# A change to a kernel

A Trainium2 kernel in Tile for eight cores. Each change is traced through the code before it is run; then its result is given, and at the end why.

## The inputs

From the reference program:

~~~python
kernel_name = 'mk_cond_seq_d1_seqx_r4_b30a02'
~~~

The reference program's inputs, by name, type and shape, before any split over the cores:

~~~text
x: bfloat16 [2, 1024, 256]
cond_1024: bfloat16 [2, 256]
L0_cond_norm1_w: bfloat16 [256]
L0_cond_film1_w: bfloat16 [256, 512]
L0_cond_film1_b: bfloat16 [512]
L0_cond_q_w: bfloat16 [256, 256]
L0_cond_q_b: bfloat16 [256]
L0_cond_k_w: bfloat16 [256, 256]
L0_cond_k_b: bfloat16 [256]
L0_cond_v_w: bfloat16 [256, 256]
L0_cond_v_b: bfloat16 [256]
L0_cond_proj_w: bfloat16 [256, 256]
L0_cond_proj_b: bfloat16 [256]
L0_cond_norm2_w: bfloat16 [256]
L0_cond_film2_w: bfloat16 [256, 512]
L0_cond_film2_b: bfloat16 [512]
L0_cond_mlp_w1: bfloat16 [256, 1024]
L0_cond_mlp_b1: bfloat16 [1024]
L0_cond_mlp_w2: bfloat16 [1024, 256]
L0_cond_mlp_b2: bfloat16 [256]
~~~

## The kernel

This version passes the check below.

~~~python
from concourse import bass, mybir
from concourse.libnrt import (
    PhysicalAddress,
    get_dma_mask_from_physical,
    logical_to_physical_core_id,
)
from concourse.masks import make_identity
F32 = mybir.dt.float32
BF16 = mybir.dt.bfloat16
ACT = mybir.ActivationFunctionType
ALU = mybir.AluOpType
AX = mybir.AxisListType
ENG = mybir.EngineType
PRE = "L0_cond_"
def input_shard_spec():
    return {"x": ("core_a", None, None), "cond_1024": ("core_a", None)}
def kernel(tc, ins, outs):
    nc = tc.nc
    out = outs[0]
    x = ins["x"]
    w = {k[len(PRE):]: v for k, v in ins.items() if k.startswith(PRE)}
    cond = ins["cond_1024"]
    with (
        tc.sbuf_pool(name="const", bufs=1) as cp,
        tc.sbuf_pool(name="junk", bufs=6) as jp,
        tc.psum_pool(name="pss", bufs=3) as pss,
        tc.psum_pool(name="psu", bufs=2) as psu,
        tc.psum_pool(name="psm", bufs=3) as psm,
        tc.manual_schedule(),
    ):
        every = cp.tile([128, 2, 7, 256], BF16, name="every")
        groups = [list(range(8))]
        condr = cp.tile([2, 128], BF16, name="condr")
        vecA = cp.tile([6, 128], BF16, name="vecA")
        qbr = cp.tile([2, 128], BF16, name="qbr")
        vecB = cp.tile([16, 128], BF16, name="vecB")
        rowb = cp.tile([128, 2, 256], BF16, name="rowb")
        xr = cp.tile([128, 8, 256], BF16, name="xr")
        own = xr
        wt = {}
        for name, cols in (("q_w", 256), ("k_w", 256), ("v_w", 256), ("proj_w", 256),
                           ("film1_w", 512), ("film2_w", 512), ("mlp_w1", 1024)):
            wt[name] = cp.tile([128, 2, cols], BF16, name=name)
        w2 = cp.tile([128, 8, 256], BF16, name="w2")
        def rows(ap, n):
            return ap[:].rearrange("(r c) -> r c", r=n)
        def wload(eng, name):
            eng.dma_start(out=wt[name][:], in_=w[name][:, :].rearrange("(k p) c -> p k c", p=128))
        wload(nc.scalar, "q_w")
        wload(nc.scalar, "k_w")
        nc.scalar.dma_start(out=condr[:], in_=cond[0, :].rearrange("(r c) -> r c", r=2))
        def film1(eng, half):
            eng.dma_start(out=wt["film1_w"][:, :, half * 256:(half + 1) * 256],
                          in_=w["film1_w"][:, half * 256:(half + 1) * 256].rearrange("(k p) c -> p k c", p=128))
        film1(nc.scalar, 0)
        nc.scalar.preload_act_table_set("natural_log_exp_and_others")
        pid = nc.sync.partition_id()
        for c in range(4):
            nc.sync.dma_start(
                out=xr[:, 2 * c:2 * c + 2, :],
                in_=x[0, bass.ds(((pid + c) % 4) * 256, 256), :].rearrange("(p t) d -> p t d", t=2),
            )
            if c == 1:
                film1(nc.sync, 1)
        wload(nc.sync, "v_w")
        wload(nc.sync, "proj_w")
        wload(nc.sync, "film2_w")
        wload(nc.sync, "mlp_w1")
        nc.sync.dma_start(out=w2[:], in_=w["mlp_w2"][:, :].rearrange("(k p) c -> p k c", p=128))
        wz = cp.tile([128, 512], BF16, name="wz")
        nc.vector.memset(wz[:], 0.0)
        ident = cp.tile([128, 128], BF16, name="ident")
        make_identity(nc, ident[:])
        onec = cp.tile([128, 1], BF16, name="onec")
        nc.vector.memset(onec[:], 1.0)
        epsb = cp.tile([128, 1], F32, name="epsb")
        nc.vector.memset(epsb[:], 1e-6)
        nc.gpsimd.dma_start(out=vecA[2:6, :], in_=rows(w["film1_b"], 4))
        nc.gpsimd.dma_start(out=vecA[0:2, :], in_=rows(w["norm1_w"], 2))
        nc.gpsimd.dma_start(out=qbr[:], in_=rows(w["q_b"], 2))
        def filler(pool, tag):
            p = pool.tile([128, 512], F32, name="wp", tag=tag)
            def fill(n, cols=128):
                for _ in range(n):
                    nc.tensor.matmul(p[:, :cols], lhsT=wz[:, :128], rhs=wz[:, :cols], start=True, stop=True)
            return fill
        with tc.collective(replica_groups=groups, shared_outs=[every[:]], sems=8) as cc:
            nc.gpsimd.dma_start(out=vecB[0:2, :], in_=rows(w["v_b"], 2))
            nc.gpsimd.dma_start(out=vecB[2:4, :], in_=rows(w["norm2_w"], 2))
            nc.gpsimd.dma_start(out=vecB[4:8, :], in_=rows(w["film2_b"], 4))
            nc.gpsimd.dma_start(out=vecB[8:16, :], in_=rows(w["mlp_b1"], 8))
            nc.gpsimd.dma_start(out=rowb[:, 0, :], in_=w["proj_b"][:].partition_broadcast(128))
            nc.gpsimd.dma_start(out=rowb[:, 1, :], in_=w["mlp_b2"][:].partition_broadcast(128))
            mhalf = cp.tile([128, 1], F32, name="mhalf")
            nc.gpsimd.memset(mhalf[:], -0.5)
            def transpose(dst_ps, src):
                nc.tensor.transpose(dst_ps, src, ident[: src.shape[0], : src.shape[0]])
            def columns(src, n, name):
                p = psm.tile([128, n], BF16, name="colp", tag="m")
                transpose(p[:], src[:])
                c = cp.tile([128, n], F32, name=name)
                nc.vector.tensor_copy(c[:], p[:])
                return c
            def wT(name, engine, pool=psm, tag="m"):
                p = pool.tile([128, 2, 256], BF16, name="wtp", tag=tag)
                for k in range(2):
                    for j in range(2):
                        transpose(p[:, k, j * 128:(j + 1) * 128], wt[name][:, j, k * 128:(k + 1) * 128])
                t = cp.tile([128, 2, 256], BF16, name=name + "T")
                engine(t[:], p[:])
                return t
            def merge(l, r, p, d):
                for j in range(2):
                    nc.tensor.matmul(p, lhsT=l[:, j, d * 128:(d + 1) * 128], rhs=r[:, j, :],
                                     start=(j == 0), stop=(j == 1))
            def film_mm(fw, condc, fps=None, cols=range(4)):
                if fps is None:
                    fps = psm.tile([128, 4], F32, name="fps", tag="m")
                for c in cols:
                    for k in range(2):
                        nc.tensor.matmul(fps[:, c:c + 1], lhsT=fw[:, k, c * 128:(c + 1) * 128],
                                         rhs=condc[:, k:k + 1], start=(k == 0), stop=(k == 1))
                return fps
            def film(fps, bias, nw, tag):
                ss = cp.tile([128, 4], F32, name="fss" + tag)
                nc.vector.tensor_tensor(out=ss[:], in0=fps[:], in1=bias, op=ALU.add)
                a = cp.tile([128, 2], F32, name="a" + tag)
                nc.vector.scalar_tensor_tensor(out=a[:], in0=ss[:, 0:2], scalar=1.0, in1=nw,
                                               op0=ALU.add, op1=ALU.mult)
                return a, ss[:, 2:4]
            def matvec(lhs, rhs):
                p = psm.tile([128, 2], F32, name="cps", tag="m")
                for m in range(2):
                    for k in range(2):
                        nc.tensor.matmul(p[:, m:m + 1], lhsT=lhs[:, k, m * 128:(m + 1) * 128],
                                         rhs=rhs[:, k:k + 1], start=(k == 0), stop=(k == 1))
                return p
            def sumsq_dve(dst, src, start=0.0):
                j = jp.tile([128, 256], BF16, name="jd", tag="jd")
                nc.vector.tensor_tensor_reduce(out=j[:], in0=src, in1=src, scale=1.0, scalar=start,
                                               op0=ALU.mult, op1=ALU.add, accum_out=dst)
            def sumsq_act(dst, src):
                j = jp.tile([128, 256], BF16, name="ja", tag="ja")
                nc.scalar.activation(out=j[:], in_=src, func=ACT.Square, accum_out=dst)
            def ln_ms(dst, ss):
                nc.scalar.activation(out=dst, in_=ss, func=ACT.Ln, scale=1.0 / 256, bias=epsb[:])
            def rstd_act(dst, lnv, ss):
                ln_ms(lnv, ss)
                nc.scalar.activation(out=dst, in_=lnv, func=ACT.Exp, scale=-0.5)
            xT = cp.tile([128, 2, 8, 128], BF16, name="xT")
            xn = cp.tile([128, 8, 256], BF16, name="xn")
            ssq = cp.tile([128, 8], F32, name="ssq")
            lnv = cp.tile([128, 8], F32, name="lnv")
            rr = cp.tile([128, 8], F32, name="rr")
            def scale_dve(t):
                nc.vector.tensor_scalar(xn[:, t, :], xr[:, t, :], rr[:, t:t + 1], None, op0=ALU.mult)
            def scale_act(t):
                nc.scalar.activation(out=xn[:, t, :], in_=xr[:, t, :], func=ACT.Copy, scale=rr[:, t:t + 1])
            def rstd_keys(c):
                rstd_act(rr[:, 2 * c:2 * c + 2], lnv[:, 2 * c:2 * c + 2], ssq[:, 2 * c:2 * c + 2])
            def xtrans_mm(c):
                p = psm.tile([128, 2, 2, 128], BF16, name="xtp", tag="m")
                for t in range(2):
                    for d in range(2):
                        transpose(p[:, d, t, :], xn[:, 2 * c + t, d * 128:(d + 1) * 128])
                return p
            def xtrans(c, copy):
                p = xtrans_mm(c)
                copy(xT[:, :, 2 * c:2 * c + 2, :], p[:])
            fill = filler(psu, "u")
            fill(5, 512)
            wqT = wT("q_w", nc.vector.tensor_copy)
            sumsq_act(ssq[:, 0:1], xr[:, 0, :])
            sumsq_dve(ssq[:, 1:2], xr[:, 1, :])
            rstd_keys(0)
            cps = psm.tile([128, 2], BF16, name="condp", tag="m")
            transpose(cps[:], condr[:])
            condc = cp.tile([128, 2], BF16, name="condc")
            nc.vector.tensor_copy(condc[:], cps[:])
            wkT = wT("k_w", nc.vector.tensor_copy)
            vcA = columns(vecA, 6, "vcA")
            fill(5)
            gp = [pss.tile([128, 256], F32, name="gps", tag="s") for d in range(2)]
            fps1 = film_mm(wt["film1_w"], condc, cols=(0, 1))
            merge(wqT, wkT, gp[0][:], 0)
            ssa = cp.tile([128, 2], F32, name="ssa")
            nc.vector.tensor_tensor(out=ssa[:], in0=fps1[:, 0:2], in1=vcA[:, 2:4], op=ALU.add)
            a1 = cp.tile([128, 2], F32, name="a1")
            nc.vector.scalar_tensor_tensor(out=a1[:], in0=ssa[:], scalar=1.0, in1=vcA[:, 0:2],
                                           op0=ALU.add, op1=ALU.mult)
            fps1s = psm.tile([128, 4], F32, name="fps", tag="m")
            film_mm(wt["film1_w"], condc, fps1s, (2, 3))
            merge(wqT, wkT, gp[1][:], 1)
            qbc_ps = psm.tile([128, 2], BF16, name="qbp", tag="m")
            transpose(qbc_ps[:], qbr[:])
            sumsq_act(ssq[:, 2:3], xr[:, 2, :])
            for t in range(2):
                scale_dve(t)
            G = cp.tile([128, 2, 256], BF16, name="G")
            nc.scalar.activation(out=G[:, 0, :], in_=gp[0][:], func=ACT.Copy, scale=a1[:, 0:1])
            s1 = cp.tile([128, 2], F32, name="s1")
            nc.vector.tensor_tensor(out=s1[:], in0=fps1s[:, 2:4], in1=vcA[:, 4:6], op=ALU.add)
            s1b = cp.tile([128, 2], BF16, name="s1b")
            nc.vector.tensor_copy(s1b[:], s1[:])
            qbc = cp.tile([128, 2], F32, name="qbc")
            nc.vector.tensor_copy(qbc[:], qbc_ps[:])
            nc.vector.tensor_scalar(G[:, 1, :], gp[1][:], a1[:, 1:2], None, op0=ALU.mult)
            sumsq_act(ssq[:, 3:4], xr[:, 3, :])
            rstd_keys(1)
            p_x0 = xtrans_mm(0)
            cqp = matvec(wt["q_w"], s1b)
            nc.vector.tensor_copy(xT[:, :, 0:2, :], p_x0[:])
            cq = cp.tile([128, 2], BF16, name="cq")
            nc.vector.tensor_tensor(out=cq[:], in0=cqp[:], in1=qbc[:], op=ALU.add)
            a1s = cp.tile([128, 2], F32, name="a1s")
            nc.vector.tensor_scalar(a1s[:], a1[:], 1.0 / 16, None, op0=ALU.mult)
            fill(6)
            PT = cp.tile([128, 2, 256], BF16, name="PT")
            pps = []
            for e in range(2):
                p = pss.tile([128, 256], F32, name="ptp", tag="s")
                for d in range(2):
                    nc.tensor.matmul(p[:], lhsT=G[:, d, e * 128:(e + 1) * 128], rhs=xT[:, d, 0:2, :],
                                     start=(d == 0), stop=(d == 1))
                pps.append(p)
                if e == 0:
                    gk = matvec(wkT, cq)
            for t in (5, 7):
                sumsq_act(ssq[:, t:t + 1], xr[:, t, :])
            nc.gpsimd.tensor_scalar(xn[:, 3, :], xr[:, 3, :], rr[:, 3:4], None, op0=ALU.mult)
            scale_dve(2)
            sumsq_dve(ssq[:, 6:7], xr[:, 6, :])
            sumsq_dve(ssq[:, 4:5], xr[:, 4, :])
            gcol = cp.tile([128, 2], F32, name="gcol")
            nc.vector.tensor_tensor(out=gcol[:], in0=gk[:], in1=a1s[:], op=ALU.mult)
            nc.scalar.activation(out=PT[:, 0, :], in_=pps[0][:], func=ACT.Identity,
                                 scale=a1s[:, 0:1], bias=gcol[:, 0:1])
            nc.vector.tensor_scalar(PT[:, 1, :], pps[1][:], a1s[:, 1:2], gcol[:, 1:2],
                                    op0=ALU.mult, op1=ALU.add)
            p_wvT = psu.tile([128, 2, 256], BF16, name="wtp", tag="u")
            for k in range(2):
                for j in range(2):
                    transpose(p_wvT[:, k, j * 128:(j + 1) * 128], wt["v_w"][:, j, k * 128:(k + 1) * 128])
            cvp = matvec(wt["v_w"], s1b)
            fill(4)
            xtrans(1, nc.vector.tensor_copy)
            rstd_act(rr[:, 4:8], lnv[:, 4:8], ssq[:, 4:8])
            xres = cp.tile([128, 2, 256], F32, name="xres")
            ownb = cp.tile([128, 2, 256], F32, name="ownb")
            AT = cp.tile([128, 2, 8, 128], BF16, name="AT")
            def score_tile():
                return pss.tile([128, 4, 128], F32, name="sp", tag="s")
            def scores(p, t, h, js=range(4)):
                for j in js:
                    for e in range(2):
                        nc.tensor.matmul(p[:, j, :], lhsT=xT[:, e, 4 * h + j, :], rhs=PT[:, e, t * 128:(t + 1) * 128],
                                         start=(j == 0 and e == 0), stop=(e == 1), skip_group_check=True)
            def exps(p, t, h):
                nc.scalar.activation(out=AT[:, t, 4 * h:4 * h + 4, :], in_=p[:], func=ACT.Exp)
            ups = [None, None]
            def values(t, h, js=None):
                if h == 0:
                    ups[t] = psu.tile([128, 256], F32, name="ups", tag="u")
                p = ups[t]
                for j in js or range(4 * h, 4 * h + 4):
                    for e in range(2):
                        nc.tensor.matmul(p[:, e * 128:(e + 1) * 128], lhsT=xn[:, j, e * 128:(e + 1) * 128], rhs=AT[:, t, j, :],
                                         start=(j == 0 and e == 0), stop=(j == 7), skip_group_check=True)
            def row_sums(t):
                for j in range(8):
                    nc.tensor.matmul(lps[:, t:t + 1], lhsT=AT[:, t, j, :], rhs=onec[:],
                                     start=(t == 0 and j == 0), stop=(j == 7), skip_group_check=True)
            s00 = score_tile()
            scores(s00, 0, 0, range(2))
            vcB = columns(vecB, 16, "vcB")
            scores(s00, 0, 0, range(2, 4))
            scale_dve(4)
            scale_act(5)
            scale_dve(6)
            scale_act(7)
            exps(s00, 0, 0)
            s10 = score_tile()
            scores(s10, 1, 0, range(2))
            cv = cp.tile([128, 2], F32, name="cv")
            nc.vector.tensor_tensor(out=cv[:], in0=cvp[:], in1=vcB[:, 0:2], op=ALU.add)
            cvb = cp.tile([128, 2, 128], BF16, name="cvb")
            nc.gpsimd.tensor_copy(cvb[:], cv[:].unsqueeze(2).to_broadcast([128, 2, 128]))
            for t in range(2):
                nc.gpsimd.tensor_tensor(out=ownb[:, t, :], in0=own[:, t, :], in1=rowb[:, 0, :], op=ALU.add)
            wvT = cp.tile([128, 2, 256], BF16, name="v_wT")
            nc.vector.tensor_copy(wvT[:], p_wvT[:])
            xtrans(2, nc.vector.tensor_copy)
            scores(s10, 1, 0, range(2, 3))
            xtrans(3, nc.vector.tensor_copy)
            wvp = cp.tile([128, 2, 256], BF16, name="wvp")
            def merge_values(d):
                p = psm.tile([128, 256], F32, name="wvpp", tag="m")
                merge(wvT, wt["proj_w"], p[:], d)
                nc.vector.tensor_scalar(wvp[:, d, :], p[:], a1[:, d:d + 1], None, op0=ALU.mult)
            merge_values(0)
            s01 = score_tile()
            scores(s01, 0, 1)
            exps(s01, 0, 1)
            values(0, 0)
            scores(s10, 1, 0, range(3, 4))
            exps(s10, 1, 0)
            fps2 = film_mm(wt["film2_w"], condc)
            merge_values(1)
            a2, s2 = film(fps2, vcB[:, 4:8], vcB[:, 2:4], "2")
            a2r = cp.tile([128, 2], F32, name="a2r")
            nc.vector.tensor_scalar(a2r[:], a2[:], 16.0, None, op0=ALU.mult)
            s11 = score_tile()
            values(0, 1)
            lps = psm.tile([128, 4], F32, name="lps", tag="m")
            row_sums(0)
            cyp = psm.tile([128, 256], F32, name="cyp", tag="m")
            for k in range(2):
                nc.tensor.matmul(cyp[:], lhsT=cvb[:, k, :], rhs=wt["proj_w"][:, k, :], start=(k == 0), stop=(k == 1))
            scores(s11, 1, 1, range(2))
            UT = cp.tile([128, 2, 2, 128], BF16, name="UT")
            rL = cp.tile([128, 2], F32, name="rL")
            x1 = cp.tile([128, 2, 256], F32, name="x1")
            h2T = cp.tile([128, 2, 2, 128], BF16, name="h2T")
            ss2 = cp.tile([128, 2], F32, name="ss2")
            r2 = cp.tile([128, 2], F32, name="r2")
            x1b = cp.tile([128, 2, 256], BF16, name="x1b")
            diag = cp.tile([128, 2, 128], BF16, name="diag")
            g = cp.tile([128, 8, 2, 128], BF16, name="g")
            res = cp.tile([128, 2, 256], BF16, name="res")
            x1p = cp.tile([128, 2, 256], F32, name="x1p")
            def collect(t):
                nc.vector.tensor_copy(UT[:, t], ups[t][:].rearrange("p (a b) -> p a b", a=2))
            def project(t, p):
                for e in range(2):
                    nc.tensor.matmul(p[:, 0:256], lhsT=UT[:, t, e, :], rhs=wvp[:, e, :], start=(e == 0), stop=(e == 1))
            def add_constant(t):
                nc.vector.tensor_tensor(out=xres[:, t, :], in0=cyp[:], in1=ownb[:, t, :], op=ALU.add)
            def add_residual(t, p):
                nc.vector.scalar_tensor_tensor(out=x1[:, t, :], in0=p[:, 0:256], scalar=rL[:, t:t + 1], in1=xres[:, t, :],
                                               op0=ALU.mult, op1=ALU.add)
            def residual(t, p):
                add_residual(t, p)
                sumsq_dve(ss2[:, t:t + 1], x1[:, t, :], 256e-6)
                nc.gpsimd.tensor_tensor(out=r2[:, t:t + 1], in0=ss2[:, t:t + 1], in1=mhalf[:], op=ALU.pow)
            def residual_out(t):
                nc.gpsimd.tensor_tensor(out=x1p[:, t, :], in0=x1[:, t, :], in1=rowb[:, 1, :], op=ALU.add)
            def norm2_copy(t):
                nc.vector.tensor_copy(x1b[:, t, :], x1[:, t, :])
            def norm2_diag(t):
                nc.vector.tensor_scalar(diag[:, t, :], ident[:], r2[:, t:t + 1], None, op0=ALU.mult)
            def norm2(t):
                ps = []
                for d in range(2):
                    p = psm.tile([128, 128], F32, name="x2p", tag="m")
                    nc.tensor.matmul(p[:], lhsT=x1b[:, t, d * 128:(d + 1) * 128], rhs=diag[:, t, :], start=True, stop=True)
                    ps.append(p)
                nc.vector.tensor_scalar(h2T[:, 0, t, :], ps[0][:], a2r[:, 0:1], s2[:, 0:1], op0=ALU.mult, op1=ALU.add)
                nc.scalar.activation(out=h2T[:, 1, t, :], in_=ps[1][:], func=ACT.Identity,
                                     scale=a2r[:, 1:2], bias=s2[:, 1:2])
            def up_bias(i):
                p = pss.tile([128, 4, 128], F32, name="m1p", tag="s")
                nc.scalar.activation(out=p[:], in_=vcB[:, 8 + 4 * i:12 + 4 * i].unsqueeze(2).to_broadcast([128, 4, 128]),
                                     func=ACT.Copy)
                return p
            def up(t, i, p):
                for j in range(4):
                    for d in range(2):
                        c = (i * 4 + j) * 128
                        nc.tensor.matmul(p[:, j, :], lhsT=wt["mlp_w1"][:, d, c:c + 128], rhs=h2T[:, d, t, :],
                                         start=False, stop=(d == 1), skip_group_check=True)
                nc.scalar.activation(out=g[:, 4 * i:4 * i + 4, t, :], in_=p[:], func=ACT.Gelu)
            def down(t, p, js, start, stop):
                for k, j in enumerate(js):
                    nc.tensor.matmul(p[:, 0:256], lhsT=g[:, j, t, :], rhs=w2[:, j, :],
                                     start=start and k == 0, stop=stop and k == len(js) - 1)
            def finish(t, p):
                nc.vector.tensor_tensor(out=res[:, t, :], in0=p[:, 0:256], in1=x1p[:, t, :], op=ALU.add)
            good = cp.tile([128, 2, 2], BF16, name="good")
            count = cp.tile([1, 1], mybir.dt.int32, name="count")
            def redo():
                nc.scalar.preload_act_table_set("natural_log_exp_and_others")
                A = cp.tile([128, 2, 8, 128], BF16, name="A")
                mx = cp.tile([128, 2, 8], F32, name="mx")
                ST = cp.tile([128, 8, 128], F32, name="ST")
                mrow = cp.tile([1, 8, 128], BF16, name="mrow")
                nm = cp.tile([128, 2], F32, name="nm")
                L2 = cp.tile([128, 2, 2], F32, name="L2")
                lnL = cp.tile([128, 2], F32, name="lnL")
                ln2 = cp.tile([128, 1], F32, name="ln2")
                sc = cp.tile([128, 256], F32, name="sc")
                eps256 = cp.tile([128, 1], F32, name="eps256")
                nc.gpsimd.memset(eps256[:], 256e-6)
                room = [psu.tile([128, 512], F32, name="room", tag="u") for h in range(2)]
                def copy(dst, src):
                    nc.scalar.activation(out=dst, in_=src, func=ACT.Copy)
                for t in range(2):
                    for h, p in enumerate(room):
                        p4 = p[:].rearrange("p (a b) -> p a b", a=4)
                        scores(p4, t, h)
                        copy(ST[:, 4 * h:4 * h + 4, :], p4)
                    nc.gpsimd.tensor_reduce(out=mrow[:], in_=ST[:], axis=AX.C, op=ALU.max)
                    for j in range(8):
                        nc.tensor.matmul(room[0][:, j:j + 1], lhsT=mrow[:, j, :], rhs=onec[0:1, :],
                                         start=(j == 0), stop=True, skip_group_check=True)
                    copy(mx[:, t, :], room[0][:, 0:8])
                    for j in range(1, 8):
                        nc.gpsimd.tensor_scalar(mx[:, t, 0:1], mx[:, t, 0:1], mx[:, t, j:j + 1], None, op0=ALU.max)
                    nc.gpsimd.tensor_scalar(nm[:, t:t + 1], mx[:, t, 0:1], -1.0, None, op0=ALU.mult)
                    for h, p in enumerate(room):
                        for e in range(2):
                            nc.tensor.matmul(p[:], lhsT=PT[:, e, t * 128:(t + 1) * 128],
                                             rhs=xT[:, e, 4 * h:4 * h + 4, :], start=(e == 0), stop=(e == 1))
                    for h, p in enumerate(room):
                        nc.scalar.activation(out=A[:, t, 4 * h:4 * h + 4, :], in_=p[:].rearrange("p (a b) -> p a b", a=4),
                                             func=ACT.Exp, bias=nm[:, t:t + 1], accum_out=L2[:, t, h:h + 1])
                    nc.scalar.activation(out=lnL[:, t:t + 1], in_=L2[:, t, 0:1], func=ACT.Ln, bias=L2[:, t, 1:2])
                    nc.scalar.activation(out=rL[:, t:t + 1], in_=lnL[:, t:t + 1], func=ACT.Exp, scale=-1.0)
                    for h, p in enumerate(room):
                        for j in range(4):
                            nc.tensor.matmul(p[:, j * 128:(j + 1) * 128], lhsT=A[:, t, 4 * h + j, :], rhs=ident[:],
                                             start=(j == 0), stop=True, skip_group_check=True)
                        copy(AT[:, t, 4 * h:4 * h + 4, :], p[:].rearrange("p (a b) -> p a b", a=4))
                    for j in range(8):
                        for e in range(2):
                            nc.tensor.matmul(room[0][:, e * 128:(e + 1) * 128], lhsT=xn[:, j, e * 128:(e + 1) * 128],
                                             rhs=AT[:, t, j, :], start=(j == 0 and e == 0), stop=(j == 7), skip_group_check=True)
                    copy(UT[:, t], room[0][:, 0:256].rearrange("p (a b) -> p a b", a=2))
                project(0, room[1])
                nc.scalar.activation(out=sc[:], in_=room[1][:, 0:256], func=ACT.Copy, scale=rL[:, 0:1])
                nc.gpsimd.tensor_tensor(out=x1[:, 0, :], in0=sc[:], in1=xres[:, 0, :], op=ALU.add)
                sumsq_act(ss2[:, 0:1], x1[:, 0, :])
                nc.scalar.activation(out=ln2[:], in_=ss2[:, 0:1], func=ACT.Ln, bias=eps256[:])
                nc.scalar.activation(out=r2[:, 0:1], in_=ln2[:], func=ACT.Exp, scale=-0.5)
                nc.scalar.preload_act_table_set("gelu_and_others")
                copy(x1b[:, 0, :], x1[:, 0, :])
                nc.scalar.activation(out=diag[:, 0, :], in_=ident[:], func=ACT.Copy, scale=r2[:, 0:1])
                for d, p in enumerate(room):
                    nc.tensor.matmul(p[:, 0:128], lhsT=x1b[:, 0, d * 128:(d + 1) * 128], rhs=diag[:, 0, :], start=True, stop=True)
                    nc.scalar.activation(out=h2T[:, d, 0, :], in_=p[:, 0:128], func=ACT.Identity,
                                         scale=a2r[:, d:d + 1], bias=s2[:, d:d + 1])
            def inverse(t):
                nc.vector.reciprocal(rL[:, t:t + 1], lps[:, t:t + 1])
            collect(0)
            inverse(0)
            u00 = up_bias(0)
            u01 = up_bias(1)
            y0 = psm.tile([128, 256], F32, name="yp", tag="m")
            project(0, y0)
            scores(s11, 1, 1, range(2, 4))
            exps(s11, 1, 1)
            nc.scalar.preload_act_table_set("gelu_and_others")
            add_constant(0)
            residual(0, y0)
            norm2_copy(0)
            values(1, 0)
            row_sums(1)
            nc.vector.tensor_scalar(good[:, 0, :], lps[:, 0:2], 1e25, None, op0=ALU.is_le)
            nc.vector.tensor_scalar(good[:, 1, :], lps[:, 0:2], 1e-25, None, op0=ALU.is_ge)
            inverse(1)
            values(1, 1, (4, 5, 6))
            for i in range(4):
                nc.tensor.matmul(lps[0:1, 2:3], lhsT=good[:, i // 2, i % 2:i % 2 + 1], rhs=onec[:],
                                 start=False, stop=(i == 3), skip_group_check=True)
            values(1, 1, (7,))
            fill = filler(psu, "u")
            fill(4)
            nc.vector.tensor_copy(count[:], lps[0:1, 2:3])
            norm2_diag(0)
            collect(1)
            norm2(0)
            fill(6)
            add_constant(1)
            y1 = psm.tile([128, 256], F32, name="yp", tag="m")
            rows_good = nc.values_load(count[:1, :1], engines=[ENG.PE, ENG.Pool, ENG.Activation], min_val=0, max_val=512,
                                       skip_runtime_bounds_check_because="a count of ones")
            with tc.If(rows_good < 512, preferred_fallthrough_block=False):
                redo()
            project(1, y1)
            u11 = up_bias(1)
            up(0, 0, u00)
            up(0, 1, u01)
            residual(1, y1)
            norm2_copy(1)
            norm2_diag(1)
            residual_out(0)
            residual_out(1)
            u10 = up_bias(0)
            d0, d1 = (psu.tile([128, 512], F32, name="m2p", tag="u") for t in range(2))
            down(0, d0, range(4), True, False)
            norm2(1)
            down(0, d0, range(4, 8), False, True)
            finish(0, d0)
            up(1, 1, u11)
            up(1, 0, u10)
            down(1, d1, range(4, 8), True, False)
            down(1, d1, range(4), False, True)
            finish(1, d1)
            oflat = out[:, :, :].rearrange("b n d -> (b n) d").rearrange("(r p t) d -> p t r d", p=128, t=2)
            sets = (((1, 2), (3, 4, 5, 6), (7,)), ((1, 2), (3,), (4,), (5, 6), (7,)))
            first = (0, 3)
            for arm in tc.SwitchCoreId([ENG.Pool, ENG.SP, ENG.Activation], n=128):
                rank = arm.logical % 8
                if rank == 0:
                    cc.wait_entry_barrier(synchronizes=[every[:]])
                    def arrive(t, k):
                        inc = 0
                        for r in sets[t][k]:
                            src = logical_to_physical_core_id(arm.logical + r)
                            inc += get_dma_mask_from_physical(src, arm.pa.phys).bit_count()
                        cc.wait_inc(cc.sems[first[t] + k], inc, acquire=[every[:, t, sets[t][k][0] - 1:sets[t][k][-1]]])
                    def store(eng, t, k):
                        lo, hi = sets[t][k][0], sets[t][k][-1] + 1
                        eng.dma_start(out=oflat[:, t, lo:hi], in_=every[:, t, lo - 1:hi - 1])
                    for t in range(2):
                        for k in range(len(sets[t])):
                            arrive(t, k)
                    nc.sync.dma_start(out=oflat[:, 0, 0], in_=res[:, 0, :])
                    store(nc.sync, 0, 0)
                    store(nc.sync, 0, 1)
                    store(nc.scalar, 0, 2)
                    nc.scalar.dma_start(out=oflat[:, 1, 0], in_=res[:, 1, :])
                    store(nc.sync, 1, 0)
                    store(nc.scalar, 1, 2)
                    store(nc.sync, 1, 3)
                    store(nc.scalar, 1, 1)
                    store(nc.sync, 1, 4)
                else:
                    root = PhysicalAddress.from_phys(logical_to_physical_core_id(arm.logical - rank))
                    mask = get_dma_mask_from_physical(arm.pa.phys, root.phys)
                    for t in range(2):
                        k = [rank in ranks for ranks in sets[t]].index(True)
                        cc.remote_dma(every[:, t, rank - 1], res[:, t, :], remote_sem=cc.sems[first[t] + k], pid=root.pnc,
                                      routing_id=root.rid, dma_engine_mask=mask)
~~~

## The check

Each version is built for the chip and then run in the instruction-level simulator with its race detector on. The run must end, and the outputs must be finite and agree with the reference within bounds. A version can fail by a data race, a semaphore race, a deadlock, NaN or inf, wrong values, a read of memory that it has not written, or a refusal by the build. The simulator fills memory that was never written with NaN and refuses most reads of bytes that still belong to an earlier tile. Tile gives a tile its slot at its first write; tiles of one tag take their slots in the order in which the code first writes them, while other ready work may be reordered; a deadlock over slots is found when the kernel is built.

## Change 1, to the kernel above

~~~diff
--- before.py
+++ after.py
@@ -32,8 +32,8 @@
         groups = [list(range(8))]
         condr = cp.tile([2, 128], BF16, name="condr")
         vecA = cp.tile([6, 128], BF16, name="vecA")
-        qbr = cp.tile([2, 128], BF16, name="qbr")
-        vecB = cp.tile([16, 128], BF16, name="vecB")
+        qbr = cp.tile([4, 128], BF16, name="qbr")
+        vecB = cp.tile([14, 128], BF16, name="vecB")
         rowb = cp.tile([128, 2, 256], BF16, name="rowb")
         xr = cp.tile([128, 8, 256], BF16, name="xr")
         own = xr
@@ -77,7 +77,8 @@
         nc.vector.memset(epsb[:], 1e-6)
         nc.gpsimd.dma_start(out=vecA[2:6, :], in_=rows(w["film1_b"], 4))
         nc.gpsimd.dma_start(out=vecA[0:2, :], in_=rows(w["norm1_w"], 2))
-        nc.gpsimd.dma_start(out=qbr[:], in_=rows(w["q_b"], 2))
+        nc.gpsimd.dma_start(out=qbr[0:2, :], in_=rows(w["q_b"], 2))
+        nc.gpsimd.dma_start(out=qbr[2:4, :], in_=rows(w["v_b"], 2))
         def filler(pool, tag):
             p = pool.tile([128, 512], F32, name="wp", tag=tag)
             def fill(n, cols=128):
@@ -85,10 +86,9 @@
                     nc.tensor.matmul(p[:, :cols], lhsT=wz[:, :128], rhs=wz[:, :cols], start=True, stop=True)
             return fill
         with tc.collective(replica_groups=groups, shared_outs=[every[:]], sems=8) as cc:
-            nc.gpsimd.dma_start(out=vecB[0:2, :], in_=rows(w["v_b"], 2))
-            nc.gpsimd.dma_start(out=vecB[2:4, :], in_=rows(w["norm2_w"], 2))
-            nc.gpsimd.dma_start(out=vecB[4:8, :], in_=rows(w["film2_b"], 4))
-            nc.gpsimd.dma_start(out=vecB[8:16, :], in_=rows(w["mlp_b1"], 8))
+            nc.gpsimd.dma_start(out=vecB[0:2, :], in_=rows(w["norm2_w"], 2))
+            nc.gpsimd.dma_start(out=vecB[2:6, :], in_=rows(w["film2_b"], 4))
+            nc.gpsimd.dma_start(out=vecB[6:14, :], in_=rows(w["mlp_b1"], 8))
             nc.gpsimd.dma_start(out=rowb[:, 0, :], in_=w["proj_b"][:].partition_broadcast(128))
             nc.gpsimd.dma_start(out=rowb[:, 1, :], in_=w["mlp_b2"][:].partition_broadcast(128))
             mhalf = cp.tile([128, 1], F32, name="mhalf")
@@ -168,7 +168,8 @@
                 p = xtrans_mm(c)
                 copy(xT[:, :, 2 * c:2 * c + 2, :], p[:])
             fill = filler(psu, "u")
-            fill(5, 512)
+            fill(4, 512)
+            fill(3)
             wqT = wT("q_w", nc.vector.tensor_copy)
             sumsq_act(ssq[:, 0:1], xr[:, 0, :])
             sumsq_dve(ssq[:, 1:2], xr[:, 1, :])
@@ -177,8 +178,11 @@
             transpose(cps[:], condr[:])
             condc = cp.tile([128, 2], BF16, name="condc")
             nc.vector.tensor_copy(condc[:], cps[:])
+            p_vcA = psm.tile([128, 6], BF16, name="colp", tag="m")
+            transpose(p_vcA[:], vecA[:])
+            vcA = cp.tile([128, 6], F32, name="vcA")
+            nc.vector.tensor_copy(vcA[:], p_vcA[:])
             wkT = wT("k_w", nc.vector.tensor_copy)
-            vcA = columns(vecA, 6, "vcA")
             fill(5)
             gp = [pss.tile([128, 256], F32, name="gps", tag="s") for d in range(2)]
             fps1 = film_mm(wt["film1_w"], condc, cols=(0, 1))
@@ -191,7 +195,7 @@
             fps1s = psm.tile([128, 4], F32, name="fps", tag="m")
             film_mm(wt["film1_w"], condc, fps1s, (2, 3))
             merge(wqT, wkT, gp[1][:], 1)
-            qbc_ps = psm.tile([128, 2], BF16, name="qbp", tag="m")
+            qbc_ps = psm.tile([128, 4], BF16, name="qbp", tag="m")
             transpose(qbc_ps[:], qbr[:])
             sumsq_act(ssq[:, 2:3], xr[:, 2, :])
             for t in range(2):
@@ -202,7 +206,7 @@
             nc.vector.tensor_tensor(out=s1[:], in0=fps1s[:, 2:4], in1=vcA[:, 4:6], op=ALU.add)
             s1b = cp.tile([128, 2], BF16, name="s1b")
             nc.vector.tensor_copy(s1b[:], s1[:])
-            qbc = cp.tile([128, 2], F32, name="qbc")
+            qbc = cp.tile([128, 4], F32, name="qbc")
             nc.vector.tensor_copy(qbc[:], qbc_ps[:])
             nc.vector.tensor_scalar(G[:, 1, :], gp[1][:], a1[:, 1:2], None, op0=ALU.mult)
             sumsq_act(ssq[:, 3:4], xr[:, 3, :])
@@ -211,7 +215,7 @@
             cqp = matvec(wt["q_w"], s1b)
             nc.vector.tensor_copy(xT[:, :, 0:2, :], p_x0[:])
             cq = cp.tile([128, 2], BF16, name="cq")
-            nc.vector.tensor_tensor(out=cq[:], in0=cqp[:], in1=qbc[:], op=ALU.add)
+            nc.vector.tensor_tensor(out=cq[:], in0=cqp[:], in1=qbc[:, 0:2], op=ALU.add)
             a1s = cp.tile([128, 2], F32, name="a1s")
             nc.vector.tensor_scalar(a1s[:], a1[:], 1.0 / 16, None, op0=ALU.mult)
             fill(6)
@@ -242,11 +246,18 @@
                 for j in range(2):
                     transpose(p_wvT[:, k, j * 128:(j + 1) * 128], wt["v_w"][:, j, k * 128:(k + 1) * 128])
             cvp = matvec(wt["v_w"], s1b)
-            fill(4)
+            cv = cp.tile([128, 2], F32, name="cv")
+            nc.vector.tensor_tensor(out=cv[:], in0=cvp[:], in1=qbc[:, 2:4], op=ALU.add)
+            cvb = cp.tile([128, 2, 128], BF16, name="cvb")
+            nc.gpsimd.tensor_copy(cvb[:], cv[:].unsqueeze(2).to_broadcast([128, 2, 128]))
             xtrans(1, nc.vector.tensor_copy)
+            fps2 = film_mm(wt["film2_w"], condc)
+            cyp = psm.tile([128, 256], F32, name="cyp", tag="m")
+            for k in range(2):
+                nc.tensor.matmul(cyp[:], lhsT=cvb[:, k, :], rhs=wt["proj_w"][:, k, :], start=(k == 0), stop=(k == 1))
             rstd_act(rr[:, 4:8], lnv[:, 4:8], ssq[:, 4:8])
             xres = cp.tile([128, 2, 256], F32, name="xres")
-            ownb = cp.tile([128, 2, 256], F32, name="ownb")
+            cyb = cp.tile([128, 256], F32, name="cyb")
             AT = cp.tile([128, 2, 8, 128], BF16, name="AT")
             def score_tile():
                 return pss.tile([128, 4, 128], F32, name="sp", tag="s")
@@ -271,27 +282,32 @@
                     nc.tensor.matmul(lps[:, t:t + 1], lhsT=AT[:, t, j, :], rhs=onec[:],
                                      start=(t == 0 and j == 0), stop=(j == 7), skip_group_check=True)
             s00 = score_tile()
-            scores(s00, 0, 0, range(2))
-            vcB = columns(vecB, 16, "vcB")
-            scores(s00, 0, 0, range(2, 4))
+            scores(s00, 0, 0)
+            p_vcB = psm.tile([128, 14], BF16, name="colp", tag="m")
+            transpose(p_vcB[:], vecB[:])
             scale_dve(4)
             scale_act(5)
             scale_dve(6)
-            scale_act(7)
+            scale_dve(7)
             exps(s00, 0, 0)
             s10 = score_tile()
             scores(s10, 1, 0, range(2))
-            cv = cp.tile([128, 2], F32, name="cv")
-            nc.vector.tensor_tensor(out=cv[:], in0=cvp[:], in1=vcB[:, 0:2], op=ALU.add)
-            cvb = cp.tile([128, 2, 128], BF16, name="cvb")
-            nc.gpsimd.tensor_copy(cvb[:], cv[:].unsqueeze(2).to_broadcast([128, 2, 128]))
-            for t in range(2):
-                nc.gpsimd.tensor_tensor(out=ownb[:, t, :], in0=own[:, t, :], in1=rowb[:, 0, :], op=ALU.add)
             wvT = cp.tile([128, 2, 256], BF16, name="v_wT")
             nc.vector.tensor_copy(wvT[:], p_wvT[:])
             xtrans(2, nc.vector.tensor_copy)
-            scores(s10, 1, 0, range(2, 3))
             xtrans(3, nc.vector.tensor_copy)
+            scores(s10, 1, 0, range(2, 4))
+            exps(s10, 1, 0)
+            cyc = cp.tile([128, 256], F32, name="cyc")
+            nc.scalar.activation(out=cyc[:], in_=cyp[:], func=ACT.Copy)
+            nc.gpsimd.tensor_tensor(out=cyb[:], in0=cyc[:], in1=rowb[:, 0, :], op=ALU.add)
+            for t in range(2):
+                nc.gpsimd.tensor_tensor(out=xres[:, t, :], in0=own[:, t, :], in1=cyb[:], op=ALU.add)
+            vcB = cp.tile([128, 14], F32, name="vcB")
+            nc.vector.tensor_copy(vcB[:], p_vcB[:])
+            a2, s2 = film(fps2, vcB[:, 2:6], vcB[:, 0:2], "2")
+            a2r = cp.tile([128, 2], F32, name="a2r")
+            nc.vector.tensor_scalar(a2r[:], a2[:], 16.0, None, op0=ALU.mult)
             wvp = cp.tile([128, 2, 256], BF16, name="wvp")
             def merge_values(d):
                 p = psm.tile([128, 256], F32, name="wvpp", tag="m")
@@ -302,21 +318,12 @@
             scores(s01, 0, 1)
             exps(s01, 0, 1)
             values(0, 0)
-            scores(s10, 1, 0, range(3, 4))
-            exps(s10, 1, 0)
-            fps2 = film_mm(wt["film2_w"], condc)
             merge_values(1)
-            a2, s2 = film(fps2, vcB[:, 4:8], vcB[:, 2:4], "2")
-            a2r = cp.tile([128, 2], F32, name="a2r")
-            nc.vector.tensor_scalar(a2r[:], a2[:], 16.0, None, op0=ALU.mult)
             s11 = score_tile()
             values(0, 1)
             lps = psm.tile([128, 4], F32, name="lps", tag="m")
             row_sums(0)
-            cyp = psm.tile([128, 256], F32, name="cyp", tag="m")
-            for k in range(2):
-                nc.tensor.matmul(cyp[:], lhsT=cvb[:, k, :], rhs=wt["proj_w"][:, k, :], start=(k == 0), stop=(k == 1))
-            scores(s11, 1, 1, range(2))
+            scores(s11, 1, 1)
             UT = cp.tile([128, 2, 2, 128], BF16, name="UT")
             rL = cp.tile([128, 2], F32, name="rL")
             x1 = cp.tile([128, 2, 256], F32, name="x1")
@@ -333,8 +340,6 @@
             def project(t, p):
                 for e in range(2):
                     nc.tensor.matmul(p[:, 0:256], lhsT=UT[:, t, e, :], rhs=wvp[:, e, :], start=(e == 0), stop=(e == 1))
-            def add_constant(t):
-                nc.vector.tensor_tensor(out=xres[:, t, :], in0=cyp[:], in1=ownb[:, t, :], op=ALU.add)
             def add_residual(t, p):
                 nc.vector.scalar_tensor_tensor(out=x1[:, t, :], in0=p[:, 0:256], scalar=rL[:, t:t + 1], in1=xres[:, t, :],
                                                op0=ALU.mult, op1=ALU.add)
@@ -359,7 +364,7 @@
                                      scale=a2r[:, 1:2], bias=s2[:, 1:2])
             def up_bias(i):
                 p = pss.tile([128, 4, 128], F32, name="m1p", tag="s")
-                nc.scalar.activation(out=p[:], in_=vcB[:, 8 + 4 * i:12 + 4 * i].unsqueeze(2).to_broadcast([128, 4, 128]),
+                nc.scalar.activation(out=p[:], in_=vcB[:, 6 + 4 * i:10 + 4 * i].unsqueeze(2).to_broadcast([128, 4, 128]),
                                      func=ACT.Copy)
                 return p
             def up(t, i, p):
@@ -442,14 +447,12 @@
                 nc.vector.reciprocal(rL[:, t:t + 1], lps[:, t:t + 1])
             collect(0)
             inverse(0)
+            y0 = psm.tile([128, 256], F32, name="yp", tag="m")
+            project(0, y0)
             u00 = up_bias(0)
             u01 = up_bias(1)
-            y0 = psm.tile([128, 256], F32, name="yp", tag="m")
-            project(0, y0)
-            scores(s11, 1, 1, range(2, 4))
             exps(s11, 1, 1)
             nc.scalar.preload_act_table_set("gelu_and_others")
-            add_constant(0)
             residual(0, y0)
             norm2_copy(0)
             values(1, 0)
@@ -469,7 +472,6 @@
             collect(1)
             norm2(0)
             fill(6)
-            add_constant(1)
             y1 = psm.tile([128, 256], F32, name="yp", tag="m")
             rows_good = nc.values_load(count[:1, :1], engines=[ENG.PE, ENG.Pool, ENG.Activation], min_val=0, max_val=512,
                                        skip_runtime_bounds_check_because="a count of ones")
~~~

### Trace

1. Hunks in order.
- `qbr` becomes [4,128]; `vecB` becomes [14,128].
- v_b moves to `qbr[2:4]`, so the vecB rows shift down by 2.
- The first fill is split into 4 and 3.
- vcA is transposed before wkT, on tag "m".
- `qbp`/`qbc` get four columns; cq reads `qbc[:, 0:2]`.
- cv, cvb, fps2 and cyp move up next to `xtrans(1)`; `cyb` replaces `ownb`.
- scores(s00) is whole; `p_vcB` is transposed there and copied later; scale 7 moves to DVE.
- exps(s10), cyc, cyb, xres, vcB and film follow `xtrans(3)`.
- The old cyp, fps2 and `add_constant` are removed; scores(s11) is whole.
- up_bias reads `6 + 4 * i:10 + 4 * i`; y0 is projected before u00.

2. Do rows and columns agree? vecB holds norm2_w in 0:2, film2_b in 2:6 and mlp_b1 in 6:14. `film(fps2, vcB[:, 2:6], vcB[:, 0:2], "2")` takes bias and weight in that order. up_bias with i=0 reads 6:10, and with i=1 reads 10:14, the last column. In qbr, q_b is in 0:2 and v_b in 2:4; cq reads 0:2 and `in1=qbc[:, 2:4]` feeds cv. All 14 rows of vecB and all 4 of qbr are written by DMAs before their transposes, so nothing unwritten is read.

3. Are the new transposes legal? Input [14,128] with `ident[:14,:14]` gives [128,14] BF16; [4,128] gives [128,4]. Both counts are even and unit-step; the Trainium skill's PSUM page says a 2-byte transpose writes slots in pairs, and whole aligned pairs land correctly. DVE then reads BF16 from PSUM, which that page permits.

4. Does GpSimd touch PSUM? The path is `activation(out=cyc[:], in_=cyp[:], func=ACT.Copy)` on ACT, then Pool adds `cyc` and `rowb[:, 0, :]`, then `own` and `cyb`. All Pool operands lie in SBUF. The shapes are [128,256] throughout; t=0 and t=1 fill both halves of xres. Each operand is a tile that Tile tracks, so cross-engine waits are generated.

5. Is the constant the same? Before: xres = cyp + (own + proj_b). Now: own + (cyp + proj_b), still F32 in cyc, cyb and xres. Only rounding order differs. Both `residual` and `redo` read `xres`, and both come after the Pool writes. No call to `add_constant` remains in the printed diff: both were removed with its definition. `ownb` likewise has no reader left.

6. PSUM tag "m" has 3 slots. First writes in order: wtp(q), condp, colp(vcA), wtp(k), fps1, fps1s, qbp, xtp0, cqp, gk, cvp, xtp1, fps2, cyp, colp(vcB), xtp2, xtp3, wvpp0, wvpp1, lps, yp0, x2p pair, yp1, x2p pair. Early part: condp is released by condc, colp by vcA, wtp(k) by wkT; fps1 by ssa, fps1s by s1, qbp by qbc, cqp by cq. gk is released by gcol, cvp by cv and xtp1 by its copy. None of those releases needs a later "m" tile.

7. The middle trip: at `xtrans(2)`, fps2, cyp and p_vcB hold all three slots. Who frees one? fps2 is freed by film, which needs vcB. p_vcB is freed by `nc.vector.tensor_copy(vcB[:], p_vcB[:])`, written after `xtrans(3)`. cyp is freed by the cyc copy, written after `exps(s10, 1, 0)`. If every engine kept the written order, DVE would reach vcB only after the xtp2 copy, and ACT would reach cyc only after scores that PE issues after xtp2: a cycle.

8. Is that cycle one of data or only of written order? The vcB copy depends on p_vcB alone, whose input is vecB. scores(s10) for j=2,3 needs chunk 1 of xT and PT, not chunk 2; exps(s10) and cyc then follow. So no release depends on xtp2 by data. By the stated rule, only first writes of one tag keep their order, while other ready work may be reordered. The vcB copy can therefore go ahead of the blocked transpose, and xtp2 takes p_vcB's slot. The body of `tc.manual_schedule()` is not printed, so how far it pins the order remains unseen; this is the weakest point.

9. The later "m" tiles: xtp3 follows when xtp2 is copied, or when film or cyc releases a slot. lps lives until the `count` copy; yp0 is released by add_residual(0). The two x2p tiles of norm2(0) need two slots, and cyp is no longer held to the end, so pressure there is lower than before.

10. Tag "s", 3 slots: gps pair, ptp pair, s00, s10, s01, s11, u00, u01, u11, u10. s11 takes a slot after one of the first three exps. u00 and u01 need two more exps, all independent of u tiles. u11 follows exps(s11) or up(0,0). No wait returns to itself.

11. Do the `start=False` matmuls in `up` still find bits set? Each score tile starts with j=0, e=0 and then covers all 512 columns. The PSUM page states a matmul sets the bits of its columns, and ACT writes do not change them. Every "s" slot has carried a full score tile by then, so the bias written by up_bias is accumulated upon.

12. Accumulation groups: film_mm starts a column per group, with each earlier column finished, so a cleared bit does no harm. scores(s10) is split at 2, and `start=(j == 0 and e == 0)` fires only in the first part. cyp opens and closes its own group in its own bank.

13. Tag "u", 2 slots: wp, p_wvT, ups0, ups1, wp, then room or m2p. p_wvT is freed by wvT. The removed `fill(4)` only drops a use of the first wp. These lines feed nothing.

14. Moved reads: fps2 needs film2_w and condc; cyp needs proj_w and cvb. The loads of film2_w and proj_w are issued on the sync queue near the top, and cvb is written before cyp. `redo` uses PE, Pool and ACT only, as the `engines` list of `values_load` requires. Semaphore lines at the end are untouched.

15. Could the moved cv chain close a loop? PE waits for cvb, which needs cv on DVE, which needs cvp already issued on PE, and qbc. It is a straight chain.

16. Weighing: indices, operands and values close. The riskiest access is the first write of xtp2 with all "m" slots held; it is closed by the vcB copy, which has no dependence on xtp2 and can run early. If the order were pinned strictly, a slot deadlock at build would come first. The forecast is a pass, with that reservation.

Verdict before the run: it passes the check (chance of passing: 62 in 100).

### Result

The version deadlocked.

~~~text
concourse.bass_interp.DeadlockException: Deadlock detected!
Tile xtp_360 (needed by I-361, InstMatmult from kernel.py::97) is waiting for a slot of tag 'm' of pool 'psm' (bufs=3); all of that tag's slots are held by colp_346, cyp_329, fps_320.
If the tiles on a line above must be live at the same time, raise bufs= for their tag or give some of them another tag.
Core 0, ins I-362, InstMatmult from kernel.py::97 deadlocked waiting for instruction I-361, InstMatmult from kernel.py::97 to start in instruction I-362
Core 0, ins I-363, InstMatmult from kernel.py::97 deadlocked waiting for instruction I-362, InstMatmult from kernel.py::97 to start in instruction I-363
Core 0, ins I-365, InstTensorCopy from kernel.py::169 deadlocked waiting for instruction I-364, InstMatmult from kernel.py::97 to complete in instruction I-365
Core 0, ins I-365, InstTensorCopy from kernel.py::169 deadlocked waiting for instruction I-361, InstMatmult from kernel.py::97 to complete in instruction I-365
Core 0, ins I-365, InstTensorCopy from kernel.py::169 deadlocked waiting for instruction I-362, InstMatmult from kernels/tile
~~~

## Trying a fix

Step 7 found the fault: `colp_346`, `cyp_329` and `fps_320` are `p_vcB`, `cyp` and `fps2`, holding all three "m" slots when I-361 first writes `xtp_360`. Step 8's escape fails. Copying `vcB` before `xtrans(2)` frees one slot; its input is ready. The message is cut.

~~~diff
--- before.py
+++ after.py
@@ -295,4 +295,6 @@
             wvT = cp.tile([128, 2, 256], BF16, name="v_wT")
             nc.vector.tensor_copy(wvT[:], p_wvT[:])
+            vcB = cp.tile([128, 14], F32, name="vcB")
+            nc.vector.tensor_copy(vcB[:], p_vcB[:])
             xtrans(2, nc.vector.tensor_copy)
             xtrans(3, nc.vector.tensor_copy)
@@ -304,6 +306,4 @@
             for t in range(2):
                 nc.gpsimd.tensor_tensor(out=xres[:, t, :], in0=own[:, t, :], in1=cyb[:], op=ALU.add)
-            vcB = cp.tile([128, 14], F32, name="vcB")
-            nc.vector.tensor_copy(vcB[:], p_vcB[:])
             a2, s2 = film(fps2, vcB[:, 2:6], vcB[:, 0:2], "2")
             a2r = cp.tile([128, 2], F32, name="a2r")
~~~

The copy needs only the transpose of `vecB`, already issued on PE, so xtp2 gets its slot. Its own DVE copy then frees that slot for xtp3. `film` frees fps2 for the first wvpp tile, and cyc frees cyp without a further "m" tile. Tags "s" and "u" close in written order as well. No tile or byte is added; a second fault hidden behind the deadlock is the remaining risk. Chance of passing: 88 in 100.

The patched version passed the check.

The run confirms that the one moved copy lets the version end with correct values; the patched version was not run on a chip. The patch cures the fault and keeps all of the change except the late place of the `vcB` copy, which now stands ahead of the `xtp` copies on the Vector queue. `fps2` and `cyp` still hold two slots across both transposes, so these take turns in one. The first `wvpp` tile does not rest on `film` alone, as the try suggests: the copy of xtp3, written before `film` on the Vector queue, already releases a slot. No other printed place needs mending.

## Why change 1 failed

Under `tc.manual_schedule()` a slot is released only when the last access to its tile, here a read, is reached in its engine's written order. A reader whose inputs are ready does not overtake an earlier instruction of its own engine that waits, directly or through another engine, for that slot. Here the `vcB` copy stands behind the copy of xtp2 on the Vector queue, and that copy waits for the transposes on PE that have no slot. The message does not state this rule; it follows from a holder whose reader needs nothing from the blocked tile.

Before the change, `columns` copied its tile out at once, and `fps2` and `cyp` were first written after `xtrans(3, ...)`.

On a chip. The build stops while the instructions are being ordered, so no program exists and nothing reaches a chip.

The trace in hindsight. Step 7 found the tile, the three holders and the cycle. Step 8 then dismissed it by saying "The vcB copy can therefore go ahead of the blocked transpose". That applied the general remark that other ready work may be reordered, without testing it against `tc.manual_schedule()`, which step 8 itself named as its weakest point. The code is interleaved by hand, as where `scores(s10, 1, 0, range(2))` stands before `xtrans(2, ...)`, which hints that text order is the schedule. Step 16 rested the pass on the same claim.

Step 9 fails too where it lets film or cyc release a slot for xtp3: in written order both come after `xtrans(3, ...)`. In the patched version it is the copy of xtp2 that opens the slot. Step 10 makes the same slip, without harm, where it lets `up(0, 0, u00)` release a slot for u11: its Gelu is written after the activation that first writes u11, so only `exps(s11, 1, 1)` can serve.

To carry over. When a change under `tc.manual_schedule()` moves the first writes of tiles earlier or their reads later, count the live tiles of the tag at each later first write, taking the written order per engine. Where all slots are held, require a releasing access (the last read, or the last write of a tile that nobody reads) that its engine reaches without waiting, directly or through another engine, for the new tile; a read written before that first write, as in the patch, is the plain case.
